# A change to a kernel

A Trainium2 kernel in raw Bass. Each change is traced through the code before it is run; then its result is given, and at the end why.

## The inputs

From the reference program:

~~~python
kernel_name = 'mk_decoder_postln_d1_seqx_r4_ef0be5'
~~~

The reference program's inputs, by name, type and shape:

~~~text
x: float32 [4, 512, 256]
ctx_768: float32 [4, 64, 192]
L0_attn_Wq: float32 [256, 256]
L0_attn_bq: float32 [256]
L0_attn_Wk: float32 [256, 256]
L0_attn_bk: float32 [256]
L0_attn_Wv: float32 [256, 256]
L0_attn_bv: float32 [256]
L0_attn_Wo: float32 [256, 256]
L0_attn_bo: float32 [256]
L0_xattn_w_q: float32 [256, 1024]
L0_xattn_w_k: float32 [192, 1024]
L0_xattn_w_v: float32 [192, 1024]
L0_xattn_w_out: float32 [1024, 256]
L0_xattn_b_out: float32 [256]
L0_ffn_Wg: float32 [8, 256]
L0_ffn_W1: float32 [8, 256, 1024]
L0_ffn_b1: float32 [8, 1024]
L0_ffn_W2: float32 [8, 1024, 256]
L0_ffn_b2: float32 [8, 256]
~~~

## The kernel

This version passes the check below. Parts that the changes do not touch are left out, as marked.

~~~python
import concourse.bass as bass
from concourse import mybir
from contextlib import ExitStack
F32 = mybir.dt.float32
F16 = mybir.dt.float16
I32 = mybir.dt.int32
U32 = mybir.dt.uint32
ALU = mybir.AluOpType
ACT = mybir.ActivationFunctionType
AX = mybir.AxisListType
NB, S, D = 4, 512, 256
T = NB * S
NQ = S // 128
NT = T // 128
DC = D // 128
H, HD = 16, 16
PAIRS = H // 2
GROUPS = H // 4
XH, XD, KV, DCOND = 16, 64, 64, 192
# ... lines 20 to 22 left out
SLOTS = 256
# ... lines 24 to 26 left out
WS = 64.0
XS = 16.0
QS = 4.0
# ... lines 30 to 41 left out
UNITS = GROUPS * NQ
def project_steps(first):
    return ([("xT", 2 * first + n) for n in range(2)] + [("q", 4 * first + n) for n in range(4)]
            + [("v", 2 * first + n) for n in range(2)])
def prepare_steps():
    second = project_steps(1)
    steps = project_steps(0) + [("cT", 0), ("cT", 1), ("W", 0), ("W", 1)] + second[0:2]
    work = [(kind, n, k) for kind, n in [("kv", n) for n in range(4)] for k in range(4)]
    work += [(kind, n, None) for kind, n in second[2:]]
    work += [(kind, n, k) for n in range(2 * NB) for kind in ("A", "VW") for k in range(4)]
    first, last, m = 6, 6 + 16 + 6 + 30, 0
    for at, (kind, n, k) in enumerate(work):
        steps.append((kind + "+", 4 * n + k) if k is not None and k < 3 else (kind, n))
        upto = len(MAXES) * min(max(at - first, 0), last - first) // (last - first)
        if at == last + 1:
            steps += [("mT", 0), ("mT", 1)]
        steps += [("m", k) for k in range(m, upto)]
        m = upto
    return steps
def alpha_steps():
    steps, n = [("s", 0), ("s", 1)], 0
    for u in range(UNITS):
        gr, j = u // NQ, u % NQ
        upto = len(MAXES) * (gr * 10 + (3, 5, 6, 10)[j]) // (10 * GROUPS)
        half = (n + upto + 1) // 2
        if u + 1 < UNITS:
            steps.append(("s", 2 * u + 2))
        steps += [("m", k) for k in range(n, half)]
        if u + 1 < UNITS:
            steps.append(("s", 2 * u + 3))
        if u + 1 < UNITS:
            steps += [("m", k) for k in range(half, upto)]
        steps.append(("w", u))
        if j == 1 and gr > 0:
            steps.append(("ct", gr - 1))
        if u + 1 == UNITS:
            steps += [("m", k) for k in range(half, upto)]
        if u == UNITS - 2:
            steps.append(("cx", 0))
        n = upto
# ... lines 82 to 101 stand in the diff
    if not isinstance(value, int) or value > 0:
        eng.wait_ge(sem, value)
class Projection:
    def __init__(self, nc, k, g, hi_count, s):
        self.nc, self.k, self.g, self.hi_count, self.s = nc, k, g, hi_count, s
    def pe_x(self, pe, i, n, loaded):
        slot, value = self.g.at(i, "xT", n)
        pe.wait_ge(self.s["x_in"], loaded)
        positive(pe, self.g.empty[slot], value)
        c = n % 2
        for t in range(NQ):
            last = self.nc.tensor.transpose(self.g.banks[slot][:, t * 128:t * 128 + 128],
                                            self.k["x_tok"][:, t, c * 128:c * 128 + 128], self.k["ident"][:, :])
        last.then_inc(self.g.full[slot], 1)
    def pe_q(self, pe, i, n):
        if n % 4 == 0:
            for c in range(2):
                slot, value = self.g.at(i, "xT", n // 4 * 2 + c)
                pe.wait_ge(self.g.empty[slot], value + 1)
        slot, value = self.g.at(i, "q", n)
        pe.wait_ge(self.g.empty[slot], value)
        w, m, w_hl, xT = n % 4 // 2, n % 2, self.k["w_hl"], self.k["xT"]
        three(self.nc, self.g.banks[slot][:, :], lambda hl, c: w_hl[:, hl, w, c, m * 128:m * 128 + 128],
              lambda hl, c: xT[:, hl, c, :], DC).then_inc(self.g.full[slot], 1)
    def pe_v(self, pe, i, n):
        slot, value = self.g.at(i, "v", n)
        pe.wait_ge(self.g.empty[slot], value)
        w_hl, xT = self.k["w_hl"], self.k["xT"]
        for t in range(2):
            at = (2 * (n % 2) + t) * 128
            last = three(self.nc, self.g.banks[slot][:, t * D:t * D + D], lambda hl, c: xT[:, hl, c, at:at + 128],
                         lambda hl, c: w_hl[:, hl, 2, c, :], DC)
        last.then_inc(self.g.full[slot], 1)
    def act_x(self, act, i, n):
        slot, value = self.g.at(i, "xT", n)
        act.wait_ge(self.g.full[slot], value + 1)
        self.nc.scalar.activation(self.k["xT"][:, 0, n % 2, :], self.g.banks[slot][:, :], ACT.Copy,
                                  scale=XS).then_inc(self.s["hi_done"], 1)
    def act_q(self, act, i, n, before):
        qf = self.k["qf"]
        slot, value = self.g.at(i, "q", n)
        act.wait_ge(self.g.full[slot], value + 1)
        positive(act, self.s["qlo_done"], before + max(n - 1, 0))
        self.nc.scalar.activation(qf[:, n % 2, :], self.g.banks[slot][:, :], ACT.Identity,
                                  bias=self.k["qk_bias"][:, n % 4 // 2, n % 2:n % 2 + 1],
                                  scale=QS / (WS * XS) * (HD ** -0.5 if n % 4 < 2 else 1.0)
                                  ).then_inc(self.g.empty[slot], 1)
    def dve_x(self, dve, i, n):
        slot, _ = self.g.at(i, "xT", n)
        xT = self.k["xT"]
        dve.wait_ge(self.s["hi_done"], self.hi_count(i, "xT", n))
        self.nc.vector.scalar_tensor_tensor(xT[:, 1, n % 2, :], self.g.banks[slot][:, :], XS, xT[:, 0, n % 2, :],
                                            ALU.mult, ALU.subtract).then_inc(self.g.empty[slot], 1)
    def dve_v(self, dve, i, n, copied):
        slot, value = self.g.at(i, "v", n)
        dve.wait_ge(self.g.full[slot], value + 1)
        positive(dve, self.s["v_copied"], copied)
        self.nc.vector.scalar_tensor_tensor(
            self.k["v_next"][:, 2 * (n % 2):2 * (n % 2) + 2, :], self.g.banks[slot][:, :]
            .rearrange("p (t d) -> p t d", t=2), 1.0 / (WS * XS),
            self.k["b_rows"][:, 1:2, :].to_broadcast([128, 2, D]), ALU.mult, ALU.add).then_inc(self.g.empty[slot], 1)
    def dve_q(self, dve, i, n, stored):
        slot, value = self.g.at(i, "q", n)
        if n % 4 == 0:
            positive(dve, self.s["qk_stored"], stored)
        dve.wait_ge(self.g.empty[slot], value + 1)
        self.nc.vector.tensor_copy(self.k["qk"][:, 0, n % 4, :], self.k["qf"][:, n % 2, :]
                                   ).then_inc(self.s["qhi_done"], 1)
    def pool_q(self, pool, n, before):
        qf, qk = self.k["qf"], self.k["qk"]
        pool.wait_ge(self.s["qhi_done"], before + n + 1)
        self.nc.gpsimd.tensor_tensor(qk[:, 1, n % 4, :], qf[:, n % 2, :], qk[:, 0, n % 4, :],
                                     ALU.subtract).then_inc(self.s["qlo_done"], 1)
    def pool_v(self):
        self.nc.gpsimd.tensor_copy(self.k["v_aug"][:, :, :, 0:HD], self.k["v_next"][:, :, :]
                                   .rearrange("p t (h d) -> p t h d", h=H)).then_inc(self.s["v_copied"], 1)
    def sp_store(self, sp, b):
        for hl in range(2):
            sp.dma_start(self.k["dram"]["qk"][bass.ds(b * 4 * D + hl * 2 * D, 2 * D), :]
                         .rearrange("(m p) s -> p m s", p=128), self.k["qk"][:, hl, :, :]
                         ).then_inc(self.s["qk_stored"], 16)
    def sp_stack(self, sp, b, qs, ks, done):
        rows = self.k["dram"]["qk"][bass.ds(b * 4 * D, 4 * D), :].rearrange(
            "(l t p r d) s -> l t r d p s", l=2, t=2, r=2, d=HD)
        for t, (dst, parts) in enumerate(((qs, (0, 0, 1)), (ks, (0, 1, 0)))):
            for par in range(2):
                for n, hl in enumerate(parts):
                    row = 64 * par + n * HD
                    sp.dma_start(dst[row:row + HD, :, :], rows[hl, t, par, :, :, :]).then_inc(done, 16)
# ... lines 191 to 210 left out
def prepare_block(nc, ctx, dram, keep):
    def sb(name, shape, dt=F32):
        return ctx.enter_context(nc.sbuf_tensor(name, shape, dt))
    def sem(name):
        return ctx.enter_context(nc.semaphore(name))
# ... lines 216 to 223 left out
    wout = sb("wout", [128, 2, PAIRS, D], F16)
    KT = NB * KV // 128
    cond = sb("cond", [128, KT, DCOND])
    cT = sb("cT", [128, 2, NB * KV])
    kvT = sb("kvT", [128, 2, 2, PAIRS, NB * KV], F16)
# ... lines 229 to 236 stand in the diff
    s = {name: sem("p_" + name) for name in ("x_in", "hi_done", "qlo_done", "qhi_done", "qk_stored", "v_copied")}
    hi_done = s["hi_done"]
    w_in = [sem(f"w_in{i}") for i in range(2)]
    wkv_in = [sem(f"wkv_in{i}") for i in range(2)]
    b_in, r_in, c_in, wq_in, wo_in = sem("b_in"), sem("r_in"), sem("c_in"), sem("wq_in"), sem("wo_in")
# ... lines 242 to 245 left out
    m_stored, m_in, xr_in = sem("pm_stored"), sem("pm_in"), sem("pxr_in")
    staged = [sem(f"staged{i}") for i in range(4)]
    project = Projection(nc, keep, g, hi_count, s)
    PIECES = [step for step in PREPARE if step[0] in ("A", "VW")]
    def piece(use, hl, par):
        return stage[:, use % 4, hl, :].rearrange("p (b r x k) -> p r x b k", b=NB, r=2, x=2)[:, par, :, :, :]
    block = ctx.enter_context(nc.Block())
    @block.sync
    def _(sp):
        def tokens(b, dst, done):
            sp.dma_start(dst[:, :, :], dram["x"][b * S:b * S + S, :]
                         .rearrange("(t p) d -> p t d", p=128)).then_inc(done, 16)
        def store(pieces):
            for kind, m in pieces:
                n = PIECES.index((kind, m))
                slot, value = r.at(0, kind, m)
                sp.wait_ge(r.empty[slot], value + 1)
                if kind == "A":
# ... lines 264 to 266 left out
                    src = stage[:, n % 4, :, :].rearrange("p l (b n) -> p l b n", b=NB)
# ... lines 268 to 274 left out
        tokens(0, keep["x_tok"], s["x_in"])
# ... lines 276 to 288 left out
        tokens(0, keep["x_res"], xr_in)
        slot, value = g.at(0, "xT", 1)
        sp.wait_ge(g.full[slot], value + 1)
        tokens(1, keep["x_tok"], s["x_in"])
        sp.wait_ge(s["qlo_done"], 4)
        project.sp_store(sp, 0)
        sp.wait_ge(s["qk_stored"], 32)
        sp.wait_ge(stack_set, 4)
        project.sp_stack(sp, 0, keep["qs_e"], keep["ks_e"], stack_in)
        slot, value = g.at(0, "xT", 3)
        sp.wait_ge(g.full[slot], value + 1)
        tokens(2, keep["x_tok"], s["x_in"])
        sp.wait_ge(s["qlo_done"], 8)
        project.sp_store(sp, 1)
        sp.wait_ge(s["qk_stored"], 64)
        project.sp_stack(sp, 1, keep["qs_m"], keep["ks_m"], next_in)
        before = PREPARE.index(("mT", 1))
        store([step for step in PIECES if PREPARE.index(step) < before])
        for n in range(2):
            slot, value = g.at(0, "mT", n)
            sp.wait_ge(g.empty[slot], value + 1)
        sp.dma_start(dram["m"], keep["neg_maxT"][:, :]).then_inc(m_stored, 16)
        sp.wait_ge(m_stored, 16)
# ... lines 312 to 320 left out
        sp.wait_ge(s["x_in"], 48)
        sp.wait_ge(xr_in, 16)
    @block.gpsimd
    def _(pool):
# ... lines 325 to 334 left out
        P.memset(keep["qs_e"][:, :, :], 0.0).then_inc(stack_set, 1)
        P.memset(keep["ks_e"][:, :, :], 1.0).then_inc(stack_set, 1)
# ... lines 337 to 340 left out
        P.memset(keep["qs_m"][:, :, :], 0.0).then_inc(stack_set, 1)
        P.memset(keep["ks_m"][:, :, :], 1.0).then_inc(stack_set, 1)
        for n in range(4):
            project.pool_q(pool, n, 0)
        for n in range(2):
            slot, value = g.at(0, "v", n)
            pool.wait_ge(g.empty[slot], value + 1)
# ... lines 348 to 351 left out
    def _(act):
        A = nc.scalar
        def hi(out, bank, kind, n, scale):
            slot, value = r.at(0, kind, n)
            act.wait_ge(r.full[slot], value + 1)
            A.activation(out, bank(R[slot]), ACT.Copy, scale=scale).then_inc(hi_done, 1)
        for kind, n in PREPARE:
            if kind == "xT":
                project.act_x(act, 0, n)
                if n == 1:
                    for w in range(2):
                        act.wait_ge(w_in[w], 2 * 16)
                        A.activation(w_hl[:, 0, 2 * w:2 * w + 2, :, :].rearrange("p w c n -> p (w c n)"),
                                     w_f[:, 2 * w:2 * w + 2, :, :].rearrange("p w c n -> p (w c n)"), ACT.Copy,
                                     scale=WS).then_inc(w_hi, 1)
# ... lines 367 to 369 left out
            elif kind == "cT":
# ... lines 371 to 373 left out
                A.activation(cT[0:rows, n, :], G[slot][0:rows, 0:NB * KV], ACT.Copy).then_inc(g.empty[slot], 1)
            elif kind == "W":
                hi(wqT[:, 0, n * 4:n * 4 + 4, :].rearrange("p k n -> p (k n)"), lambda b: flat(b[:, :, :]), kind, n, WS)
            elif kind == "kv":
                hi(kvT[:, 0, n // 2, n % 2 * 4:n % 2 * 4 + 4, :].rearrange("p k n -> p (k n)"),
                   lambda b: flat(b[:, :, :]), kind, n, XS)
                if n == 1:
                    act.wait_ge(wo_in, 16)
                    A.activation(wout[:, 0, :, :].rearrange("p k n -> p (k n)"), flat(wout_f[:, :, :]), ACT.Copy,
                                 scale=WS).then_inc(wout_hi, 1)
            elif kind in ("A", "VW"):
                use = PIECES.index((kind, n))
                if use >= 4:
                    act.wait_ge(staged[use % 4], use // 4 * 32)
# ... lines 388 to 396 left out
            elif kind == "mT":
                slot, value = g.at(0, kind, n)
                act.wait_ge(g.full[slot], value + 1)
                A.activation(keep["neg_maxT"][:, n * 256:n * 256 + 256], G[slot][0:H, 0:256], ACT.Copy, scale=-1.0
                             ).then_inc(g.empty[slot], 1)
    @block.vector
    def _(dve):
# ... lines 404 to 407 left out
        def lo(out, bank, high, kind, n, scale):
            slot, _ = r.at(0, kind, n)
            dve.wait_ge(hi_done, hi_count(0, kind, n))
            V.scalar_tensor_tensor(out, bank(R[slot]), scale, high, ALU.mult, ALU.subtract).then_inc(r.empty[slot], 1)
        for kind, n in PREPARE:
# ... lines 413 to 439 left out
            elif kind == "A":
                use = PIECES.index((kind, n))
                slot, _ = r.at(0, kind, n)
# ... lines 443 to 449 left out
                last.then_inc(r.empty[slot], 1)
            elif kind == "VW":
                use = PIECES.index((kind, n))
                lo(stage[:, use % 4, 1, :], lambda b: flat(b[:, :, :]), stage[:, use % 4, 0, :], kind, n, 1.0 / XS)
            elif kind == "m":
                slot, value = g.at(0, kind, n)
                dve.wait_ge(g.full[slot], value + 1)
                reduce_maxima(nc, keep, G[slot], MAXES[n]).then_inc(g.empty[slot], 1)
    @block.tensor
    def _(pe):
# ... lines 460 to 464 left out
        def read(slots, kind, n):
            slot, value = slots.at(0, kind, n)
            pe.wait_ge(slots.empty[slot], value + 1)
        pe.wait_ge(consts, 1)
        for kind, n in PREPARE:
# ... lines 470 to 511 left out
            elif kind in ("A", "A+"):
# ... lines 513 to 524 left out
                if k == 3:
                    last.then_inc(r.full[r.at(0, "A", n)[0]], 1)
            elif kind in ("VW", "VW+"):
                n, k = (n, 3) if kind == "VW" else (n // 4, n % 4)
                if n == 0 and k == 0:
                    for m in range(2, 4):
                        read(r, "kv", m)
# ... lines 532 to 536 left out
                for p in (2 * k, 2 * k + 1):
                    at = 64 * (p % 2)
                    last = three(nc, flat(R[r.at(0, "VW", n)[0]][:, :, :])[at:at + 64, p // 2 * D:p // 2 * D + D],
                                 lambda hl, _: kvT[rows, hl, 1, p, b * KV:b * KV + KV],
                                 lambda hl, _: wout[rows, hl, p, :], 1)
                if k == 3:
                    last.then_inc(r.full[r.at(0, "VW", n)[0]], 1)
            elif kind == "m":
# ... lines 545 to 547 left out
                score_maxima(nc, keep, bank, MAXES[n], keep["qs_e"], keep["ks_e"]).then_inc(full, 1)
            elif kind == "mT":
                if n == 0:
                    for m in range(len(MAXES) - 4, len(MAXES)):
                        read(g, "m", m)
                bank, full = opened(g, kind, n)
                for t in range(2):
                    last = M.transpose(bank[0:H, t * 128:t * 128 + 128], keep["rowmax"][:, 2 * n + t, :], ident[:, :])
                last.then_inc(full, 1)
def attention_block(nc, ctx, dram, keep):
    START = 1
    def sb(name, shape, dt=F32):
        return ctx.enter_context(nc.sbuf_tensor(name, shape, dt))
    def sem(name):
        return ctx.enter_context(nc.semaphore(name))
    ident, w_hl, b_rows, power = keep["ident"], keep["w_hl"], keep["b_rows"], keep["power"]
    x2_all, x_res, v_aug = keep["x2_all"], keep["x_res"], keep["v_aug"]
    qs_e, ks_e, qs_m, ks_m = keep["qs_e"], keep["ks_e"], keep["qs_m"], keep["ks_m"]
    probs = sb("probs", [128, 4, 2, S])
    cu = sb("cu", [128, 2, S])
    inv = sb("inv", [128, GROUPS, NQ, 4])
    ctx_tok = sb("ctx_tok", [128, NQ, D])
    ctxT = sb("ctxT", [128, 2, DC, S], F16)
    x1 = sb("x1", [128, NQ, D])
    x1_b = sb("x1_b", [128, NQ, D])
    x1T = sb("x1T", [128, 2, DC, S], F16)
# ... lines 574 to 579 left out
    xsum = sb("xsum", [128, NQ, XH])
    xinv = sb("xinv", [128, NQ, XH])
    pT = sb("pT", [128, 2, 2, PAIRS, 128], F16)
    a_x = sb("a_x", [128, 2, DC, XA], F16)
    vw = sb("vw", [128, 2, PAIRS, D], F16)
# ... lines 585 to 601 stand in the diff
    ax_in, vw_in, xr_in = sem("ax_in"), sem("vw_in"), sem("xr_in")
    stack_e, stack_m, m_stored = sem("stack_e"), sem("stack_m"), sem("m_stored")
    probs_ready, probs_used, exp_seen = sem("probs_ready"), sem("probs_used"), sem("exp_seen")
    stats_seen = sem("stats_seen")
    xb_done, x1b_done, x1_ready, x2_ready = sem("xb_done"), sem("x1b_done"), sem("x1_ready"), sem("x2_ready")
    var_done, rstd_done, pool_step, dve_step = sem("var_done"), sem("rstd_done"), sem("pool_step"), sem("dve_step")
    e_exp, e_inv, e_prob = sem("e_exp"), sem("e_inv"), sem("e_prob")
    project = Projection(nc, keep, g, hi_count, s)
    SCORES = 2 * UNITS
    block = ctx.enter_context(nc.Block())
    @block.sync
    def _(sp):
        for free in (g.full[0], g.full[1], g.empty[0], g.empty[1], r.full[0], r.full[1], r.empty[0], r.empty[1],
                     pt.full[0], pt.empty[0],
                     pv_empty[0], pv_empty[1], probs_used, stack_e, stack_m, qk_stored, qlo_done, m_stored, x2_ready,
                     x_in, xr_in, v_copied):
            sp.sem_inc(free, START)
        def load_ax(b):
            sp.dma_start(a_x[:, :, :, :].rearrange("p l c n -> p (l c n)"),
                         dram["ax"][bass.ds(b * 128, 128), :]).then_inc(ax_in, 16)
        def load_vw(b):
            sp.dma_start(vw[:, :, :, :].rearrange("p l k n -> p (l k n)"),
# ... lines 624 to 661 stand in the diff
        P = nc.gpsimd
        def root(i, n):
            pool.wait_ge(var_done, i * 4 + n + 1)
            P.tensor_tensor(rstd[:, 2 * n:2 * n + 2], meanvar[:, 2 * n:2 * n + 2, 1], power[:, 0:2],
                            ALU.add).then_inc(pool_step, 1)
# ... lines 667 to 673 stand in the diff
                pool.sem_inc(exp_seen, 1)
                diag = probs[:, n % 4, :, 0:128]
                P.affine_select(out=diag, in_=diag, compare_op=ALU.is_ge, fill=0.0, base=0,
                                pattern=[[0, 2], [1, 128]], channel_multiplier=-1).then_inc(probs_ready, 1)
                if n == SCORES // 2:
# ... lines 679 to 691 stand in the diff
            for t in range(NQ):
                pool.wait_ge(e_inv, i * NQ + t + 1)
                e3 = e_x[:, t, :].rearrange("p (h k) -> p h k", h=XH)
                P.tensor_tensor(e3, e3, xinv[:, t, :].unsqueeze(2).to_broadcast([128, XH, KV]),
# ... lines 696 to 701 stand in the diff
        def hi(i, kind, n, out, slots, bank, scale):
# ... lines 703 to 709 stand in the diff
            for n in range(SCORES):
                u = n // 2
                gr, j = u // NQ, u % NQ
                slot, value = r.at(i, "s", n)
                act.wait_ge(r.full[slot], value + 1)
                act.wait_ge(probs_used, i * UNITS + max(u - 1, 0) + START)
                A.activation(probs[:, n % 4, :, 0:S - 128 * j], R[slot][:, :, 0:S - 128 * j], ACT.Exp,
                             scale=1.0 / (QS * QS)).then_inc(r.empty[slot], 1)
                if j == 0 and n % 2 == 1 and gr > 0:
# ... lines 719 to 735 stand in the diff
                slot, value = r.at(i, "S", t)
                act.wait_ge(r.empty[slot], value + 1)
                A.activation(e_x[:, t, :], e_x[:, t, :], ACT.Exp,
                             scale=XD ** -0.5 / (WS * XS)).then_inc(e_exp, 1)
            def p_hi(t):
                slots, kind = turned(t)
                hi(i, kind, t, pT[:, t % 2, 0, :, :].rearrange("p k q -> p (k q)"), slots, lambda b: flat(b[:, :, :]), WS)
            x_exp(0)
            x_exp(1)
            p_hi(0)
            x_exp(2)
            p_hi(1)
# ... lines 748 to 759 stand in the diff
                dve.wait_ge(dve_step, i * STEPS_DVE + count[0])
            def lo(kind, n, out, slots, bank, high, scale):
                slot, _ = slots.at(i, kind, n)
                dve.wait_ge(hi_done, hi_count(i, kind, n))
                V.scalar_tensor_tensor(out, bank(slots.banks[slot]), scale, high, ALU.mult, ALU.subtract
                                       ).then_inc(slots.empty[slot], 1)
            def normalize(gr):
                slot, value = g.at(i, "ct", gr)
                dve.wait_ge(g.full[slot], value + 1)
                bank = G[slot][:, :].rearrange("p (t h d) -> p t h d", t=NQ, h=4)
                after(V.reciprocal(inv[:, gr, :, :], bank[:, :, :, HD]))
                V.tensor_tensor(ctx_tok[:, :, gr * 64:gr * 64 + 64].rearrange("p t (h d) -> p t h d", h=4),
                                bank[:, :, :, 0:HD], inv[:, gr, :, :].unsqueeze(3).to_broadcast([128, NQ, 4, HD]),
                                ALU.mult).then_inc(g.empty[slot], 1)
            def moments(n, buf):
# ... lines 775 to 778 left out
                dve.sem_inc(stats_seen, 1)
# ... lines 780 to 782 left out
            def scaled(n, out, buf, done):
                dve.wait_ge(rstd_done, i * 4 + n + 1)
                for t in range(n % 2 * 2, n % 2 * 2 + 2):
                    at = n // 2 * NQ + t
                    dst = out[:, t:t + 1, :] if out is buf else out[:, bass.ds(i * NQ + t, 1), :]
# ... lines 788 to 794 stand in the diff
                    reduce_maxima(nc, keep, G[slot], MAXES[n]).then_inc(g.empty[slot], 1)
                elif kind == "ct":
# ... lines 797 to 805 stand in the diff
                dve.wait_ge(g.full[slot], value + 1)
                V.scalar_tensor_tensor(x1[:, 2 * n:2 * n + 2, :],
                                       G[slot][:, :].rearrange("p (t d) -> p t d", t=2), 1.0 / (WS * XS),
                                       x_res[:, 2 * n:2 * n + 2, :], ALU.mult, ALU.add).then_inc(g.empty[slot], 1)
                dve.wait_ge(g.empty[slot], value + 1)
# ... lines 811 to 818 stand in the diff
                slot, value = r.at(i, "S", t)
                dve.wait_ge(r.full[slot], value + 1)
                s3 = flat(R[slot][:, :, :]).rearrange("p (h k) -> p h k", h=XH)
                after(V.tensor_reduce(xmax[:, t, :], s3, AX.X, ALU.max))
                V.tensor_tensor(e_x[:, t, :].rearrange("p (h k) -> p h k", h=XH), s3,
                                xmax[:, t, :].unsqueeze(2).to_broadcast([128, XH, KV]),
                                ALU.subtract).then_inc(r.empty[slot], 1)
# ... lines 826 to 830 left out
            def p_lo(t):
                high = pT[:, t % 2, 0, :, :].rearrange("p k q -> p (k q)")
                slots, kind = turned(t)
                lo(kind, t, pT[:, t % 2, 1, :, :].rearrange("p k q -> p (k q)"), slots, lambda b: flat(b[:, :, :]), high, WS)
            def x_out(t):
                slot, value = g.at(i, "O", t)
                dve.wait_ge(g.full[slot], value + 1)
                V.scalar_tensor_tensor(x2[:, t, :], G[slot][:, 0:D], 1.0 / (WS * WS), x1_b[:, t, :],
                                       ALU.mult, ALU.add).then_inc(g.empty[slot], 1)
                if t % 2 == 1:
                    dve.wait_ge(g.empty[slot], value + 1)
# ... lines 842 to 850 stand in the diff
            p_lo(1)
            x_sum(2)
            x_sum(3)
            dve.wait_ge(x2_ready, i * 2 + START)
            dve.wait_ge(x1b_done, i + 1)
# ... lines 856 to 858 left out
            p_lo(2)
            p_lo(3)
            scaled(2, x2_all, x2, x2_ready)
            x_out(2)
            x_out(3)
# ... lines 864 to 873 stand in the diff
                return slots.banks[slot], slots.full[slot]
            def read(slots, kind, n):
                slot, value = slots.at(i, kind, n)
                pe.wait_ge(slots.empty[slot], value + 1)
            def transposed(kind, c, src):
                bank, full = opened(g, kind, c)
                for t in range(NQ):
                    last = M.transpose(bank[:, t * 128:t * 128 + 128], src[:, t, c * 128:c * 128 + 128], ident[:, :])
                last.then_inc(full, 1)
            def score(n):
                gr, j, k = n // 2 // NQ, n // 2 % NQ, n % 2
                bank, full = opened(r, "s", n)
                p = 2 * gr + k
                for par in range(2):
                    rows = slice(64 * par, 64 * par + ROWS)
                    last = M.matmul(bank[:, par, 0:S - 128 * j], ks_e[rows, p, 128 * j:128 * j + 128],
                                    qs_e[rows, p, 128 * j:S], start=True, stop=True)
                last.then_inc(full, 1)
            def weigh(u):
                gr, j = u // NQ, u % NQ
                if j == 0:
                    pe.wait_ge(pv_empty[gr % 2], i * 2 + gr // 2 + START)
                pe.wait_ge(probs_ready, i * SCORES + 2 * u + 2)
                for hd in range(4):
                    last = M.matmul(PV[32 * hd:32 * hd + 32, gr % 2, 128 * j:S], v_aug[:, j, 4 * gr + hd, :],
                                    probs[:, (2 * u + hd // 2) % 4, hd % 2, 0:S - 128 * j],
                                    start=(j == 0), stop=(j == NQ - 1))
                last.then_inc(probs_used, 1)
            def tokens(gr):
                pe.wait_ge(pv_empty[gr % 2], i * 2 + gr // 2 + 1 + START)
                bank, full = opened(g, "ct", gr)
                for t in range(NQ):
                    last = M.transpose(bank[:, t * 128:t * 128 + 128], cu[:, gr % 2, t * 128:t * 128 + 128], ident[:, :])
                last.then_inc(full, 1)
# ... lines 908 to 914 stand in the diff
                    weigh(n)
                elif kind == "ct":
                    tokens(n)
                elif kind == "cx":
                    for gr in (2 * n, 2 * n + 1):
                        read(g, "ct", gr)
                    transposed(kind, n, ctx_tok)
                elif kind == "m":
                    bank, full = opened(g, kind, n)
                    score_maxima(nc, keep, bank, MAXES[n], qs_m, ks_m).then_inc(full, 1)
                elif kind == "mT":
                    if n == 0:
                        read(g, "m", len(MAXES) - 2)
                        read(g, "m", len(MAXES) - 1)
                    bank, full = opened(g, kind, n)
                    for t in range(2):
# ... lines 931 to 941 stand in the diff
                    project.pe_q(pe, i, n)
                elif kind == "v":
                    project.pe_v(pe, i, n)
                elif kind == "o":
                    if n == 0:
                        for c in range(DC):
                            read(g, "cx", c)
                    bank, full = opened(g, kind, n)
                    for t in range(2):
                        at = (2 * n + t) * 128
                        last = three(nc, bank[:, t * D:t * D + D], lambda hl, c: ctxT[:, hl, c, at:at + 128],
                                     lambda hl, c: w_hl[:, hl, 3, c, :], DC)
                    last.then_inc(full, 1)
                elif kind == "xa":
                    pe.wait_ge(x1_ready, i * 2 + 2)
                    transposed(kind, n, x1)
                elif kind == "S":
                    if n == 0:
                        pe.wait_ge(ax_in, i * 16 + 16)
                        for c in range(DC):
                            read(g, "xa", c)
# ... lines 963 to 967 left out
                elif kind in ("T", "Tp"):
# ... lines 969 to 974 left out
                elif kind == "O":
                    if n == 0:
                        pe.wait_ge(vw_in, i * 16 + 16)
                    slots, name = turned(n)
                    read(slots, name, n)
# ... lines 980 to 985 stand in the diff
        return ctx.enter_context(nc.sbuf_tensor(name, shape, dt))
    def sem(name):
        return ctx.enter_context(nc.semaphore(name))
    before = sb("before", [128, 128], F16)
# ... lines 990 to 1012 left out
    slot = sb("slot", [128, 2, NT], I32)
# ... lines 1014 to 1040 left out
    xT = sb("xT2", [128, 2, 2 * DC, SLOTS], F16)
# ... lines 1042 to 1089 left out
        return isinstance(n, int) and n in values
# ... lines 1091 to 1094 left out
    def _(sp):
# ... lines 1096 to 1128 left out
    def _(pool):
# ... lines 1130 to 1149 left out
        def gather(n, q):
# ... lines 1151 to 1153 left out
            pool.sem_inc(gather_seen, 1)
# ... lines 1155 to 1158 left out
        def scatter(n, q):
            pool.wait_ge(dst_done, n + 1)
            pool.wait_ge(y_done, n + 1)
            pool.sem_inc(scatter_seen, 1)
# ... lines 1163 to 1166 left out
        def step(n, j, q):
# ... lines 1168 to 1183 left out
    def _(act):
        A = nc.scalar
        act.wait_ge(wg_in, 16)
        A.activation(wg[:, 0, :, :], wg_f[:, :, :], ACT.Copy, scale=WS).then_inc(wg_hi, 1)
        for n in range(NT // 2 + 1):
            if n < NT // 2:
                A.activation(xhl[:, 2 * n:2 * n + 2, 0:D], z[:, 2 * n:2 * n + 2, :], ACT.Copy,
                             scale=XS).then_inc(x_hi, 1)
# ... lines 1192 to 1196 left out
            A.activation(xT[:, 1, :, :], XBS[1][:, :, :], ACT.Copy).then_inc(lt_act, 1)
        act.wait_ge(gap_done, 1)
        A.activation(gate[:, 1, :], gap[:, :], ACT.Exp).then_inc(gexp_done, 1)
        def w1_high(n, j, q):
# ... lines 1201 to 1203 left out
            A.activation(w1[:, q, 0, :, :].rearrange("p c f -> p (c f)"),
                         w1f[:, q, :, :].rearrange("p c f -> p (c f)"), ACT.Copy, scale=WS).then_inc(w1_hi, 1)
        def step(n, j, q):
# ... lines 1207 to 1220 left out
            A.activation(w2[:, q, 0, :, :].rearrange("p m d -> p (m d)"),
                         w2f[:, q, :, :].rearrange("p m d -> p (m d)"), ACT.Copy, scale=WS).then_inc(w2_hi, 1)
# ... lines 1223 to 1225 left out
    def _(dve):
        V = nc.vector
        count = [0]
        def after(ins):
            count[0] += 1
            ins.then_inc(rt_step, 1)
            dve.wait_ge(rt_step, count[0])
# ... lines 1233 to 1238 left out
        for n in range(NT // 2):
# ... lines 1240 to 1247 left out
            V.tensor_copy(xT[:, 0, :, :], XBS[0][:, :, :]).then_inc(lt_dve, 1)
# ... lines 1249 to 1277 left out
        at = 0
# ... lines 1279 to 1302 left out
        for c in range(2):
            ct = slice(c * NT, c * NT + NT)
# ... lines 1305 to 1325 left out
        def ready(n, j, q):
            e = nc.vector.value_load(eid[0:1, bass.ds(n, 1)], min_val=0, max_val=NE - 1)
            V.tensor_copy(b1[:, q, :], b1T[:, bass.ds(e * FM, FM)]).then_inc(b1_done, 1)
            dve.wait_ge(xt_full, n + 1)
            V.tensor_copy(xT[:, q, :, :], XB[:, :, :]).then_inc(xt_done, 1)
            V.tensor_copy(src[:, 1 - q, :], src_f[:, bass.ds(n * HALVES + HALVES, HALVES)]).then_inc(src_done, 1)
# ... lines 1332 to 1336 left out
        def output(n, j, q):
            e = nc.vector.value_load(eid[0:1, bass.ds(n, 1)], min_val=0, max_val=NE - 1)
            V.tensor_copy(b2[:, q, :], b2_rows[:, bass.ds(e * D, D)]).then_inc(b2_done, 1)
            if not is_int(n, 0, 1):
                dve.wait_ge(y_out[q], j * HALVES * 16)
            V.tensor_copy(dst[:, q, :], dst_f[:, bass.ds(n * HALVES, HALVES)]).then_inc(dst_done, 1)
# ... lines 1343 to 1346 left out
        def step(n, j, q):
            if not is_int(n, 0, 1):
                dve.wait_ge(y_full, n - 1)
            for b in range(4):
                pair = slice(2 * b, 2 * b + 2)
                dve.wait_ge(h_gelu, 4 * n + b + 1)
                V.tensor_scalar(h[:, q, 0, pair, :], hf[:, pair, :], XS, None, ALU.mult).then_inc(h_hi, 1)
# ... lines 1354 to 1394 left out
    def _(pe):
# ... lines 1396 to 1449 left out
        def step(n, j, q):
# ... lines 1451 to 1467 left out
def decoder_layer(nc, dram):
    def buffers(ctx, keep, *names):
        for name, shape, dt in names:
            keep[name] = ctx.enter_context(nc.sbuf_tensor(name, shape, dt))
    with ExitStack() as outer:
        keep = {"dram": dram}
# ... lines 1474 to 1503 left out
    arrays, dram = {}, {}
# ... lines 1505 to 1508 left out
        elif short in ("bq", "bk"):
# ... lines 1510 to 1514 left out
        dram[short] = nc.dram_tensor("in_" + short, a.shape, mybir.dt.from_np(a.dtype), kind="ExternalInput").ap()
# ... lines 1516 to 1519 left out
        dram[name] = nc.dram_tensor("scratch_" + name, shape, dt).ap()
# ... lines 1521 to 1523 left out
~~~

## The check

Each version is built for the chip and then run in the instruction-level simulator with its race detector on. The run must end, and the outputs must be finite and agree with the reference within bounds. A version can fail by a data race, a semaphore race, a deadlock, NaN or inf, wrong values, a read of memory that it has not written, or a refusal by the build. The simulator fills memory that was never written with NaN and refuses most reads of bytes that still belong to an earlier tile.

## Change 1, to the kernel above

~~~diff
--- before.py
+++ after.py
@@ -82,20 +82,37 @@
     return steps + [("ct", GROUPS - 1), ("mT", 0), ("mT", 1)]
 PREPARE = prepare_steps()
 ALPHA = alpha_steps()
+PROJECT, MAXIMA = ("xT", "q", "v"), ("m", "mT")
 BETA = [("xT", 0), ("cx", 1), ("xT", 1), ("o", 0), ("o", 1), ("q", 0), ("q", 1), ("q", 2), ("q", 3), ("xa", 0),
         ("xa", 1), ("v", 0), ("S", 0), ("S", 1), ("v", 1), ("S", 2), ("Tp", 0), ("S", 3), ("T", 1), ("O", 0), ("O", 1),
         ("Tp", 2), ("T", 3), ("O", 2), ("O", 3)]
+LOOP = NB - 2
+def trip_steps(i):
+    skipped = () if not isinstance(i, int) else PROJECT if i < NB - 1 else PROJECT + MAXIMA
+    return [step for step in ALPHA + BETA if step[0] not in skipped]
+def later(i, n):
+    return not isinstance(i, int) or i + n < NB
+def run_trips(eng, trip):
+    with eng.Fori(0, LOOP) as i:
+        trip(i)
+    for i in range(LOOP, NB):
+        trip(i)
 G_KINDS = ("xT", "q", "v", "cT", "m", "mT", "ct", "cx", "o", "xa", "O")
 R_KINDS = ("W", "kv", "A", "VW", "s", "S", "T")
 P_KINDS = ("Tp",)
 class Slots:
     def __init__(self, steps, kinds, banks, full, empty, start):
-        self.uses = [step for step in steps if step[0] in kinds]
+        self.steps, self.kinds = steps, kinds
         self.banks, self.full, self.empty, self.start = banks, full, empty, start
+    def uses(self, i):
+        return [step for step in self.steps(i) if step[0] in self.kinds]
     def at(self, i, kind, n):
-        use, k = self.uses.index((kind, n)), len(self.banks)
-        assert isinstance(i, int) or len(self.uses) % k == 0
-        return use % k, i * (len(self.uses) // k) + use // k + self.start
+        use, k = self.uses(i).index((kind, n)), len(self.banks)
+        if isinstance(i, int):
+            use += sum(len(self.uses(None if j < LOOP else j)) for j in range(i))
+            return use % k, use // k + self.start
+        assert len(self.uses(i)) % k == 0
+        return use % k, i * (len(self.uses(i)) // k) + use // k + self.start
 def flat(ap):
     return ap.rearrange("p a b -> p (a b)")
 def positive(eng, sem, value):
@@ -229,8 +246,8 @@
     stage = sb("stage", [128, 4, 2, 1024], F16)
     R = [ctx.enter_context(nc.psum_tensor(f"prR{i}", [128, 2, 512], F32)) for i in range(2)]
     G = [ctx.enter_context(nc.psum_tensor(f"prG{i}", [128, 512], F32)) for i in range(4)]
-    r = Slots(PREPARE, R_KINDS, R, [sem(f"pr_full{i}") for i in range(2)], [sem(f"pr_empty{i}") for i in range(2)], 0)
-    g = Slots(PREPARE, G_KINDS, G, [sem(f"pg_full{i}") for i in range(4)], [sem(f"pg_empty{i}") for i in range(4)], 0)
+    r = Slots(lambda _: PREPARE, R_KINDS, R, [sem(f"pr_full{i}") for i in range(2)], [sem(f"pr_empty{i}") for i in range(2)], 0)
+    g = Slots(lambda _: PREPARE, G_KINDS, G, [sem(f"pg_full{i}") for i in range(4)], [sem(f"pg_empty{i}") for i in range(4)], 0)
     HIS = [step for step in PREPARE if step[0] in ("xT", "W", "kv", "A", "VW")]
     def hi_count(i, kind, n):
         return HIS.index((kind, n)) + 1
@@ -585,17 +602,20 @@
     R = [ctx.enter_context(nc.psum_tensor(f"R{i}", [128, 2, 512], F32)) for i in range(2)]
     PV = ctx.enter_context(nc.psum_tensor("PV", [128, 2, 512], F32))
     G = [ctx.enter_context(nc.psum_tensor(f"G{i}", [128, 512], F32)) for i in range(2)]
-    r = Slots(ALPHA + BETA, R_KINDS, R, [sem(f"r_full{i}") for i in range(2)], [sem(f"r_empty{i}") for i in range(2)],
+    r = Slots(trip_steps, R_KINDS, R, [sem(f"r_full{i}") for i in range(2)], [sem(f"r_empty{i}") for i in range(2)],
               START)
-    g = Slots(ALPHA + BETA, G_KINDS, G, [sem(f"g_full{i}") for i in range(2)], [sem(f"g_empty{i}") for i in range(2)],
+    g = Slots(trip_steps, G_KINDS, G, [sem(f"g_full{i}") for i in range(2)], [sem(f"g_empty{i}") for i in range(2)],
               START)
-    pt = Slots(ALPHA + BETA, P_KINDS, [PV], [sem("pt_full")], [sem("pt_empty")], START)
+    pt = Slots(trip_steps, P_KINDS, [PV], [sem("pt_full")], [sem("pt_empty")], START)
     pv_empty = [sem(f"pv_empty{i}") for i in range(2)]
     def turned(t):
         return (pt, "Tp") if t % 2 == 0 else (r, "T")
     HIS = [("cx", 0), ("xT", 0), ("cx", 1), ("xT", 1), ("xa", 0), ("xa", 1), ("Tp", 0), ("T", 1), ("Tp", 2), ("T", 3)]
     def hi_count(i, kind, n):
-        return i * len(HIS) + HIS.index((kind, n)) + 1
+        if not isinstance(i, int):
+            return i * len(HIS) + HIS.index((kind, n)) + 1
+        here = [step for step in HIS if step[0] not in PROJECT]
+        return LOOP * len(HIS) + (i - LOOP) * len(here) + here.index((kind, n)) + 1
     s = {name: sem(name) for name in ("x_in", "hi_done", "qlo_done", "qhi_done", "qk_stored", "v_copied")}
     hi_done, x_in, v_copied, qk_stored, qlo_done = (s["hi_done"], s["x_in"], s["v_copied"], s["qk_stored"],
                                                     s["qlo_done"])
@@ -624,38 +644,43 @@
                          dram["vw"][bass.ds(b * 128, 128), :]).then_inc(vw_in, 16)
         load_ax(0)
         load_vw(0)
-        with nc.sync.Fori(0, NB) as i:
+        def trip(i):
+            if not later(i, 1):
+                return
             slot, value = g.at(i, "mT", 1)
             sp.wait_ge(g.empty[slot], value + 1)
             sp.dma_start(dram["m"], keep["neg_maxT"][:, :]).then_inc(m_stored, 16)
             sp.wait_ge(probs_used, i * UNITS + UNITS + START)
-            project.sp_stack(sp, (i + 1) % NB, qs_e, ks_e, stack_e)
+            project.sp_stack(sp, i + 1, qs_e, ks_e, stack_e)
             sp.wait_ge(m_stored, i * 16 + 16 + START)
             for par in range(2):
                 row = 64 * par + STACK
                 sp.dma_start(qs_e[row:row + 1, :, :], dram["m"][par * PAIRS:(par + 1) * PAIRS, :]
                              .unsqueeze(0)).then_inc(stack_e, 16)
-            slot, value = g.at(i, "xT", 1)
-            sp.wait_ge(g.full[slot], value + 1)
-            sp.dma_start(keep["x_tok"][:, :, :], dram["x"][bass.ds((i + 3) % NB * S, S), :]
-                         .rearrange("(t p) d -> p t d", p=128)).then_inc(x_in, 16)
+            if later(i, 2):
+                slot, value = g.at(i, "xT", 1)
+                sp.wait_ge(g.full[slot], value + 1)
+                sp.dma_start(keep["x_tok"][:, :, :], dram["x"][bass.ds((i + 3) % NB * S, S), :]
+                             .rearrange("(t p) d -> p t d", p=128)).then_inc(x_in, 16)
             slot, value = g.at(i, "o", 1)
             sp.wait_ge(g.empty[slot], value + 1)
-            sp.dma_start(x_res[:, :, :], dram["x"][bass.ds((i + 1) % NB * S, S), :]
+            sp.dma_start(x_res[:, :, :], dram["x"][bass.ds((i + 1) * S, S), :]
                          .rearrange("(t p) d -> p t d", p=128)).then_inc(xr_in, 16)
-            sp.wait_ge(qlo_done, i * 4 + 4 + START)
-            project.sp_store(sp, (i + 2) % NB)
-            sp.wait_ge(qk_stored, i * 32 + 32 + START)
-            project.sp_stack(sp, (i + 2) % NB, qs_m, ks_m, stack_m)
+            if later(i, 2):
+                sp.wait_ge(qlo_done, i * 4 + 4 + START)
+                project.sp_store(sp, i + 2)
+                sp.wait_ge(qk_stored, i * 32 + 32 + START)
+                project.sp_stack(sp, i + 2, qs_m, ks_m, stack_m)
             slot, value = r.at(i, "S", 3)
             sp.wait_ge(r.full[slot], value + 1)
-            load_ax((i + 1) % NB)
+            load_ax(i + 1)
             slot, value = g.at(i, "O", 3)
             sp.wait_ge(g.full[slot], value + 1)
-            load_vw((i + 1) % NB)
-        for done, count in ((x_in, NB * 16 + START), (xr_in, NB * 16 + START),
-                            (stack_m, NB * 12 * 16 + START), (stack_e, NB * 14 * 16 + START),
-                            (ax_in, NB * 16 + 16), (vw_in, NB * 16 + 16)):
+            load_vw(i + 1)
+        run_trips(nc.sync, trip)
+        for done, count in ((x_in, LOOP * 16 + START), (xr_in, (NB - 1) * 16 + START),
+                            (stack_m, LOOP * 12 * 16 + START), (stack_e, (NB - 1) * 14 * 16 + START),
+                            (ax_in, NB * 16), (vw_in, NB * 16)):
             sp.wait_ge(done, count)
     @block.gpsimd
     def _(pool):
@@ -667,7 +692,7 @@
             pool.wait_ge(pool_step, i * 4 + n + 1)
             P.tensor_tensor(rstd[:, 2 * n:2 * n + 2], rstd[:, 2 * n:2 * n + 2], power[:, NQ:NQ + 2],
                             ALU.pow).then_inc(rstd_done, 1)
-        with nc.gpsimd.Fori(0, NB) as i:
+        def trip(i):
             for n in range(SCORES):
                 slot, value = r.at(i, "s", n)
                 pool.wait_ge(r.empty[slot], value + 1)
@@ -679,13 +704,15 @@
                     pool.wait_ge(xr_in, i * 16 + START)
                     P.tensor_tensor(x_res[:, :, :], x_res[:, :, :],
                                     b_rows[:, 0:1, :].to_broadcast([128, NQ, D]), ALU.add).then_inc(xb_done, 1)
-            pool.wait_ge(probs_used, i * UNITS + UNITS + START)
-            pool.sem_inc(exp_seen, 1)
-            project.pool_v()
+            if later(i, 1):
+                pool.wait_ge(probs_used, i * UNITS + UNITS + START)
+                pool.sem_inc(exp_seen, 1)
+                project.pool_v()
             root(i, 0)
             root(i, 1)
-            for n in range(4):
-                project.pool_q(pool, n, i * 4)
+            if later(i, 2):
+                for n in range(4):
+                    project.pool_q(pool, n, i * 4)
             pool.wait_ge(x1_ready, i * 2 + 2)
             P.tensor_tensor(x1_b[:, :, :], x1[:, :, :],
                             b_rows[:, 2:3, :].to_broadcast([128, NQ, D]), ALU.add).then_inc(x1b_done, 1)
@@ -696,6 +723,7 @@
                                 ALU.mult).then_inc(e_prob, 1)
             root(i, 2)
             root(i, 3)
+        run_trips(nc.gpsimd, trip)
     @block.scalar
     def _(act):
         A = nc.scalar
@@ -703,7 +731,7 @@
             slot, value = slots.at(i, kind, n)
             act.wait_ge(slots.full[slot], value + 1)
             A.activation(out, bank(slots.banks[slot]), ACT.Copy, scale=scale).then_inc(hi_done, 1)
-        with nc.scalar.Fori(0, NB) as i:
+        def trip(i):
             def pv_out(gr):
                 act.wait_ge(probs_used, i * UNITS + NQ * (gr + 1) + START)
                 A.activation(cu[:, gr % 2, :], PV[:, gr % 2, :], ACT.Copy).then_inc(pv_empty[gr % 2], 1)
@@ -719,17 +747,20 @@
                     pv_out(gr - 1)
             hi(i, "cx", 0, ctxT[:, 0, 0, :], g, lambda b: b[:, :], XS)
             pv_out(GROUPS - 1)
-            act.wait_ge(m_stored, i * 16 + START)
-            for n in range(2):
-                slot, value = g.at(i, "mT", n)
-                act.wait_ge(g.full[slot], value + 1)
-                A.activation(keep["neg_maxT"][:, n * 256:n * 256 + 256], G[slot][0:H, 0:256], ACT.Copy, scale=-1.0
-                             ).then_inc(g.empty[slot], 1)
-            project.act_x(act, i, 0)
+            if later(i, 1):
+                act.wait_ge(m_stored, i * 16 + START)
+                for n in range(2):
+                    slot, value = g.at(i, "mT", n)
+                    act.wait_ge(g.full[slot], value + 1)
+                    A.activation(keep["neg_maxT"][:, n * 256:n * 256 + 256], G[slot][0:H, 0:256], ACT.Copy,
+                                 scale=-1.0).then_inc(g.empty[slot], 1)
+            if later(i, 2):
+                project.act_x(act, i, 0)
             hi(i, "cx", 1, ctxT[:, 0, 1, :], g, lambda b: b[:, :], XS)
-            project.act_x(act, i, 1)
-            for n in range(4):
-                project.act_q(act, i, n, i * 4 + START)
+            if later(i, 2):
+                project.act_x(act, i, 1)
+                for n in range(4):
+                    project.act_q(act, i, n, i * 4 + START)
             for c in range(DC):
                 hi(i, "xa", c, x1T[:, 0, c, :], g, lambda b: b[:, :], XS)
             def x_exp(t):
@@ -748,12 +779,13 @@
             x_exp(3)
             p_hi(2)
             p_hi(3)
+        run_trips(nc.scalar, trip)
     @block.vector
     def _(dve):
         V = nc.vector
         STEPS_DVE = GROUPS + 4 + 2 * NQ
-        count = [0]
-        with nc.vector.Fori(0, NB) as i:
+        def trip(i):
+            count = [0]
             def after(ins):
                 count[0] += 1
                 ins.then_inc(dve_step, 1)
@@ -788,7 +820,7 @@
                     last = V.tensor_scalar(dst, buf[:, t:t + 1, :], meanvar[:, at, 0:1], rstd[:, at:at + 1],
                                            ALU.subtract, ALU.mult)
                 last.then_inc(done, 1)
-            for kind, n in ALPHA:
+            for kind, n in trip_steps(i):
                 if kind == "m":
                     slot, value = g.at(i, kind, n)
                     dve.wait_ge(g.full[slot], value + 1)
@@ -797,9 +829,8 @@
                     normalize(n)
                 elif kind == "cx":
                     lo("cx", n, ctxT[:, 1, n, :], g, lambda b: b[:, :], ctxT[:, 0, n, :], XS)
-            project.dve_x(dve, i, 0)
-            lo("cx", 1, ctxT[:, 1, 1, :], g, lambda b: b[:, :], ctxT[:, 0, 1, :], XS)
-            project.dve_x(dve, i, 1)
+                elif kind == "xT":
+                    project.dve_x(dve, i, n)
             dve.wait_ge(xb_done, i + 1)
             for n in range(2):
                 slot, value = g.at(i, "o", n)
@@ -811,8 +842,9 @@
                 moments(n, x1)
             for n in range(2):
                 scaled(n, x1, x1, x1_ready)
-            for n in range(4):
-                project.dve_q(dve, i, n, i * 32 + START)
+            if later(i, 2):
+                for n in range(4):
+                    project.dve_q(dve, i, n, i * 32 + START)
             for c in range(DC):
                 lo("xa", c, x1T[:, 1, c, :], g, lambda b: b[:, :], x1T[:, 0, c, :], XS)
             def x_shift(t):
@@ -842,9 +874,11 @@
             x_shift(0)
             x_shift(1)
             x_sum(0)
-            project.dve_v(dve, i, 0, i + 1 + START)
+            if later(i, 2):
+                project.dve_v(dve, i, 0, i + 1 + START)
             x_sum(1)
-            project.dve_v(dve, i, 1, i + 1 + START)
+            if later(i, 2):
+                project.dve_v(dve, i, 1, i + 1 + START)
             x_shift(2)
             p_lo(0)
             x_shift(3)
@@ -864,10 +898,11 @@
             moments(3, x2)
             scaled(3, x2_all, x2, x2_ready)
             assert count[0] == STEPS_DVE, count
+        run_trips(nc.vector, trip)
     @block.tensor
     def _(pe):
         M = nc.tensor
-        with nc.tensor.Fori(0, NB) as i:
+        def trip(i):
             def opened(slots, kind, n):
                 slot, value = slots.at(i, kind, n)
                 pe.wait_ge(slots.empty[slot], value)
@@ -908,7 +943,7 @@
             pe.wait_ge(v_copied, i + START)
             pe.wait_ge(stack_e, i * 14 * 16 + START)
             pe.wait_ge(stack_m, i * 12 * 16 + START)
-            for kind, n in ALPHA:
+            for kind, n in trip_steps(i):
                 if kind == "s":
                     score(n)
                 elif kind == "w":
@@ -931,11 +966,6 @@
                         last = M.transpose(bank[0:H, t * 128:t * 128 + 128], keep["rowmax"][:, 2 * n + t, :],
                                            ident[:, :])
                     last.then_inc(full, 1)
-            for kind, n in BETA:
-                if kind == "cx":
-                    for gr in (2 * n, 2 * n + 1):
-                        read(g, "ct", gr)
-                    transposed(kind, n, ctx_tok)
                 elif kind == "xT":
                     project.pe_x(pe, i, n, i * 16 + START)
                 elif kind == "q":
@@ -980,6 +1010,7 @@
                     bank, full = opened(g, kind, n)
                     three(nc, bank[:, 0:D], lambda hl, k: pT[:, n % 2, hl, k, :],
                           lambda hl, k: vw[:, hl, k, :], PAIRS).then_inc(full, 1)
+        run_trips(nc.tensor, trip)
 def expert_block(nc, ctx, dram, keep):
     ident, ident16, z = keep["ident"], keep["ident16"], keep["x2_all"]
     def sb(name, shape, dt=F32):
~~~

### Trace

1. Diff inventory.
   - Helpers: `PROJECT`, `MAXIMA`, `LOOP = NB - 2`, `trip_steps`, `later` and `run_trips` are new. `Slots` takes a step function, and `at` sums the uses of earlier trips when `i` is an int.
   - Prepare block: `r` and `g` get `lambda _: PREPARE`.
   - Attention block: `r`, `g`, `pt` use `trip_steps`, and `hi_count` has an int branch.
   - SP: the body becomes `trip(i)`. Guards are placed on x_tok (`x_in`), the qk store (`qk_stored`) and `sp_stack` into `qs_m`/`ks_m` (`stack_m`). There is an early return for the last trip, and the final waits have new totals.
   - Pool: guards on `pool_v` and `pool_q`.
   - Activation: guards on mT, `act_x`, `act_q`.
   - Vector: `count` moves into the trip, the ALPHA loop runs over `trip_steps(i)` with an `xT` branch, and `dve_q` and `dve_v` are guarded.
   - PE: one loop over `trip_steps(i)`; the BETA `cx` branch merges with the ALPHA one.

2. Trips. `NB` = 4, so `LOOP` = 2. `Fori(0, 2)` runs i = 0, 1 with a symbolic `i`; then Python calls `trip(2)` and `trip(3)`. `later(i, n)` is True in the symbolic trips. `later(2,1)` is 3 < 4, True; `later(2,2)` is 4 < 4, False; `later(3,1)` is False. `trip_steps(2)` drops xT, q, v; `trip_steps(3)` also drops m, mT.

3. Does `Slots.at` number the static trips correctly? For i = 2, `use` gains the uses of j = 0, 1, each `self.uses(None)`. `None` is not an int, so `skipped` is `()` and the full list is counted. For i = 3 the reduced list of trip 2 is added as well. Every bank is filled in list order on every engine, so the slot is `use % k` and the value `use // k + 1`. The symbolic branch gives 2·(len/k) at the boundary, which matches. In the prepare block i is 0, so the sum is empty. That closes.

4. Does `pt` agree? Its uses are Tp 0 and Tp 2, two per trip on one bank, so trip 2 starts at 4 + 1 and trip 3 at 6 + 1. Both agree with the increments.

5. `hi_count`: HIS has 10 entries, 8 without xT. Trip 2 starts at 20 and trip 3 at 28. The scalar engine does cx 0, cx 1, xa 0, xa 1, then four p_hi per static trip, which is eight increments of `hi_done`. Closed.

6. Does merging the loops reorder anything on Vector or PE? BETA opens with xT 0, cx 1, xT 1, which is the order of the removed `dve_x(0)`, `lo cx 1`, `dve_x(1)`. The remaining BETA kinds have no branch in the printed Vector chain, whose `m` and `ct` arms name only ALPHA kinds. On PE, the `cx` arm reads `ct` 2n and 2n+1 and transposes, exactly as the removed one did. No change of order.

7. `count` is now reset per trip, while the wait uses `i * STEPS_DVE + count[0]`. Each trip makes the asserted `STEPS_DVE` = 4 + 4 + 8 = 16 increments, and none of the guarded calls uses `after`. At i = 3 the waits start at 49, with 48 already counted. Fine.

8. Now each cross-engine counter whose producer gained a guard, against its consumers. First `v_copied`: `pool_v` runs at i = 0, 1, 2. PE waits `v_copied, i + START`; at i = 3 that is 4, and the semaphore reaches 1 + 3 = 4. Satisfied. `dve_v` waits i + 2 only at i = 0, 1, which is at most 3.

9. `stack_e`: SP adds 12 stack DMAs plus 2 maxima rows, 14·16 = 224 a trip, for i = 0, 1, 2. PE at i = 3 waits 3·224 + 1 = 673; the total is 673. Satisfied, and SP's own final wait is the same number.

10. `stack_m`: `sp_stack` runs t over 2, par over 2, and three parts each, so 12 DMAs and 192 per call. The call `project.sp_stack(sp, i + 2, qs_m, ks_m, stack_m)` is now under `if later(i, 2)`, so it happens at i = 0 and 1 only. With `sp.sem_inc(free, START)` the semaphore goes 1, 193, 385 and stops. The final SP wait `LOOP * 12 * 16 + START` = 385 states the same total.

    Which wait consumes it? PE's trip has, as unchanged context, `pe.wait_ge(stack_m, i * 12 * 16 + START)`, with no `later` around it and placed before the step loop. At i = 0: 1. At i = 1: 193. At i = 2: 385, met. At i = 3: 3·192 + 1 = 577.

11. Could anything else raise `stack_m` by 192? Prepare uses `stack_in` and `next_in`, not this semaphore. Within the attention block the printed uses are the START increment, the guarded `sp_stack`, the PE wait and the final SP wait. At i = 3 SP returns at `if not later(i, 1): return`, so it issues nothing more. The value stays at 385 and PE cannot pass 577.

12. What hangs with it? PE never issues `score(0)` of trip 3, so `r.full` does not advance. Activation waits at `act.wait_ge(r.full[slot], value + 1)`, Pool at `r.empty`, and Vector at the first `ct` bank. SP passes its six final waits only if `ax_in` and `vw_in` reach 64: one load before and three in the trips, which they do. The block never ends because four engines are stuck.

13. Is there an earlier fault? `m_stored`: Activation waits i·16 + 1 at i ≤ 2, and SP adds 16 in trips 0 to 2; met. `xr_in`: Pool waits i·16 + 1 up to 49, with three loads giving 49; met. `x_in`: PE waits only at i = 0, 1, and the last is 17. `ax_in` and `vw_in` at PE i = 3 need 64; met. `qlo_done` and `qk_stored` are consumed only under guards.

14. Data in trip 2: does `pool_v` read the right batch? `v_next` was last written by `dve_v` in trip 1 for batch 3, and trip 2 copies it for trip 3. `qs_m` holds batch 3, stacked in trip 1, and the m steps of trip 2 wait for 385 before reading. `qs_e` is rewritten only after `probs_used` reaches all 16 units. No new unordered pair appears in the printed lines. Lines left out of the Vector and PE bodies are not judged.

15. Weighing: the index arithmetic, `hi_done` and the other counters close. One wait is unsatisfiable on every schedule: PE at the start of trip 3 wants `stack_m` ≥ 577 while only 385 can ever arrive. Nothing before it fails in the printed code, so the forecast is a deadlock in the last trip.

Verdict before the run: it deadlocks (chance of passing: 3 in 100).

### Result

The version deadlocked.

~~~text
DeadlockException: Deadlock detected!
simulate(): machine quiescent with 15 timeline(s) still parked — deadlock:
  The program has branches, so an instruction said to be still to come may never run.
  Core 0: PE is stuck at I-4727 (EventSemaphore, just before kernel.py:924): stack_m (Sem166) is 385 and must be >= 577. Everything found on this core that adds to it has run; SP I-1427 (DMACopy,
~~~

## Trying a fix

Step 10 holds: PE's unguarded `pe.wait_ge(stack_m, i * 12 * 16 + START)` is the message's stuck wait, 385 against 577, in trip 3. Only the dropped `m` steps read `qs_m` and `ks_m`, so the wait needs `later(i, 1)`; a restored stack would fill unused tiles.

~~~diff
--- before.py
+++ after.py
@@ -943,5 +943,6 @@
             pe.wait_ge(v_copied, i + START)
             pe.wait_ge(stack_e, i * 14 * 16 + START)
-            pe.wait_ge(stack_m, i * 12 * 16 + START)
+            if later(i, 1):
+                pe.wait_ge(stack_m, i * 12 * 16 + START)
             for kind, n in trip_steps(i):
                 if kind == "s":
~~~

PE still waits for 1, 193 and 385 in trips 0 to 2, where `m` steps read the stacked tiles, and enters trip 3 on `v_copied` 4 and `stack_e` 673, both reachable. SP's final wait for 385 stays right. The printed counters of trip 3 close. The risk is a fault hidden behind the deadlock, in left-out lines or in the first use of trip 3's slot numbers. A pass is likely. Chance of passing: 88 in 100.

The patched version passed the check.

The pass confirms that trip 3 runs to its end without the `stack_m` wait and that the outputs agree with the reference; the patched version was not run on a chip. The patch cures the fault: PE keeps the wait in trips 0 to 2, where `m` steps read the stacked tiles. It gives up nothing of the change, and the printed code shows no other wait to mend.

## Why change 1 failed

The rule is the code's own arithmetic: a wait for at least a count passes only if the increments that are really issued reach that count. Before the change SP stacked in every one of the four trips, so three calls preceded PE's fourth wait and supplied its count. A chip would hang too; the Trainium skill's page "Debugging Trainium Hangs" lists unsatisfiable semaphore waits as a cause of hangs.

The trace in hindsight. Steps 10 and 11 decide the case and hold: one sets the total against the wait, the other excludes another source. Step 12 is right that Vector stops at the first `ct` bank, because `trip_steps(3)` drops `m`. Step 14 limited its claim to the printed lines. The failing run showed that PE got through trips 0 to 2 but not their values; the pass of the patched version bears out the outputs and the counters that step 13 closed.

To carry over. When the last trips of a loop are peeled and a producer's increments are guarded out of them, evaluate every remaining wait on that semaphore, on all engines, in each peeled trip that still runs it, and compare it with the total that can have been issued by then.
